# A change to a kernel

A Trainium2 kernel in raw Bass. Each change is traced through the code before it is run; then its result is given, and at the end why.

## The inputs

The reference program's inputs, by name, type and shape:

~~~text
x: float32 [8, 112, 256]
ctx_1024: float32 [8, 375, 256]
mask_1xSxS2_ik0: int32 [1, 112, 375]
mask_BxSxS2_ik1: int32 [8, 112, 375]
g_xattn: float32 [4]
g_ffn: float32 [4]
L0_xattn_qkv_w: float32 [768, 256]
L0_xattn_qkv_b: float32 [768]
L0_xattn_sa_out_w: float32 [256, 256]
L0_xattn_sa_out_b: float32 [256]
L0_xattn_in_proj_w: float32 [768, 256]
L0_xattn_in_proj_b: float32 [768]
L0_xattn_mha_out_w: float32 [256, 256]
L0_xattn_mha_out_b: float32 [256]
L0_xattn_lin1_w: float32 [1024, 256]
L0_xattn_lin1_b: float32 [1024]
L0_xattn_lin2_w: float32 [256, 1024]
L0_xattn_lin2_b: float32 [256]
L0_xattn_ln1_g: float32 [256]
L0_xattn_ln1_b: float32 [256]
L0_xattn_ln2_g: float32 [256]
L0_xattn_ln2_b: float32 [256]
L0_xattn_ln3_g: float32 [256]
L0_xattn_ln3_b: float32 [256]
L0_ffn_W_r: float32 [256, 256]
L0_ffn_W_k: float32 [256, 256]
L0_ffn_W_v: float32 [256, 256]
L0_ffn_mu_r: float32 [256]
L0_ffn_mu_k: float32 [256]
L1_xattn_Wq: float32 [256, 128]
L1_xattn_bq: float32 [128]
L1_xattn_Wk: float32 [256, 128]
L1_xattn_bk: float32 [128]
L1_xattn_Wv: float32 [256, 128]
L1_xattn_bv: float32 [128]
L1_xattn_Wo: float32 [128, 256]
L1_xattn_bo: float32 [256]
L1_ffn_gate_w: float32 [16, 256]
L1_ffn_Wg: float32 [16, 512, 256]
L1_ffn_Wu: float32 [16, 512, 256]
L1_ffn_Wd: float32 [16, 256, 512]
L1_ffn_Ws_g: float32 [512, 256]
L1_ffn_Ws_u: float32 [512, 256]
L1_ffn_Ws_d: float32 [256, 512]
L2_xattn_Wq: float32 [256, 256]
L2_xattn_bq: float32 [256]
L2_xattn_Wk: float32 [256, 256]
L2_xattn_bk: float32 [256]
L2_xattn_Wv: float32 [256, 256]
L2_xattn_bv: float32 [256]
L2_xattn_Wo: float32 [256, 256]
L2_xattn_bo: float32 [256]
L2_ffn_ln1_w: float32 [2, 256]
L2_ffn_ln1_b: float32 [2, 256]
L2_ffn_ln2_w: float32 [2, 256]
L2_ffn_ln2_b: float32 [2, 256]
L2_ffn_wq: float32 [2, 256, 256]
L2_ffn_wk: float32 [2, 256, 256]
L2_ffn_wv: float32 [2, 256, 256]
L2_ffn_wo: float32 [2, 256, 256]
L2_ffn_bq: float32 [2, 256]
L2_ffn_bk: float32 [2, 256]
L2_ffn_bv: float32 [2, 256]
L2_ffn_bo: float32 [2, 256]
L2_ffn_gate_w: float32 [2, 256, 8]
L2_ffn_gate_b: float32 [2, 8]
L2_ffn_e_w1: float32 [2, 8, 256, 1024]
L2_ffn_e_b1: float32 [2, 8, 1024]
L2_ffn_e_w2: float32 [2, 8, 1024, 256]
L2_ffn_e_b2: float32 [2, 8, 256]
L3_xattn_w_q: float32 [256, 1024]
L3_xattn_w_k: float32 [256, 1024]
L3_xattn_w_v: float32 [256, 1024]
L3_xattn_w_o: float32 [1024, 256]
L3_ffn_w_gate: float32 [1024, 256]
L3_ffn_w_up: float32 [1024, 256]
L3_ffn_w_down: float32 [256, 1024]
~~~

## The kernel

This version passes the check below. Parts that the changes do not touch are left out, as marked.

~~~python
from contextlib import ExitStack
import numpy as np
import concourse.bass as bass
from concourse import mybir
F32 = mybir.dt.float32
BF16 = mybir.dt.bfloat16
I32 = mybir.dt.int32
U32 = mybir.dt.uint32
ALU = mybir.AluOpType
ACT = mybir.ActivationFunctionType
AX_X = mybir.AxisListType.X
B, T, C = 8, 112, 256
S2 = 375
P = 128
KC = C // P
LANES = 4
ITERS = B // LANES
# ... lines 18 to 34 left out
ROUND = 1.5 * 2.0 ** 23
# ... lines 36 to 41 left out
class Signal:
    def __init__(self, sem, base, times, lanes):
        self.sem, self.base, self.times, self.lanes = sem, base, times, lanes
    def at(self, it, r=0, j=0):
        return self.sem, it * (self.times * self.lanes) + (self.base + r * self.lanes + j + 1)
ONCE = ("rinv_ready", "rinv_spread", "rinv_out", "rinv_T", "o_T", "probs_turned", "probs_T", "probs_rest_T",
        "probs_used")
def phase_signals(known, make, turns, one, lanes, times):
    signals = {}
    for name, n in times.items():
# ... lines 52 to 56 left out
        sem, base = known[name]
# ... lines 58 to 60 left out
class Attention:
    def __init__(self, tiles, heads, d, keys, key_tiles, wq, wk, wv, bq=None, bk=None, bv=None,
# ... lines 63 to 69 left out
        self.group = 2 if self.whole_pairs else 1
        self.steps = heads // self.group
        self.stay = 2 if self.paired and not self.whole_pairs else 1
        self.wq, self.wk, self.wv, self.bq, self.bk, self.bv = wq, wk, wv, bq, bk, bv
        self.mask, self.guard, self.scale = mask, guard, float(d) ** -0.5
# ... lines 75 to 77 left out
    def rows(self, s, j):
        n = self.strip_of(s, j)
        return slice(n * self.strip, (n + 1) * self.strip)
# ... lines 81 to 85 left out
def flamingo(nc, A, out):
    ctx = ExitStack()
    with ctx:
        def sb(name, shape, dt=F32):
            return ctx.enter_context(nc.sbuf_tensor(name, shape, dt))
# ... lines 91 to 93 left out
        def phase(turns, one=(), lanes=LANES, **times):
            return phase_signals(known, make, turns, one, lanes, times)
# ... lines 96 to 117 left out
        rowmin = sb("rowmin", [T, LANES, 4])
        rowsum = sb("rowsum", [T, LANES, 8])
        rinv = sb("rinv", [T, LANES, 8])
        parity = sb("head_parity", [P, 2])
        parity_q = sb("head_parity_scaled", [P, 2])
        parity_row = sb("column_parity", [P, 2, P])
        omu = sb("one_minus_mu", [P, 4])
        norm0 = sb("norm_columns_l0", [P, 4, KC])
        normf = sb("norm_columns_f", [P, 8, KC])
        one_col = sb("one_column", [P, 1])
        zero_col = sb("zero_column", [P, 1])
        iota8 = sb("expert_number", [T, E2])
        gate_b = sb("moe_gate_bias", [T, 2, E2])
        cw = sb("moe_weight", [T, B, TOP2])
        gsm = sb("gate_small", [T, 8, LANES, E2])
        gix = sb("gate_index", [T, LANES, E2], U32)
        ids = sb("seq_experts", [T, B, TOP2], I32)
        b1q = sb("moe_b1", [P, SEQ_SLOTS, FF // P])
        tok_slot = sb("token_slots", [T, PAIRS], U32)
        tok_ids = sb("chunk_experts", [1, MAX_TURNS * TOK_SLOTS + 1], I32)
# ... lines 138 to 143 stand in the diff
        region1 = sb("region1", [P, 8720])
        stream = sb("stream", [P, 8192])
        LB = 4864
        arena = sb("arena", [P, LANES * LB])
        at = {"n": 0}
        def cut(region, words, dt=F32):
            n = at["n"]
            at["n"] = n + words
            ap = region[:, n:n + words]
            return ap if dt == F32 else ap.bitcast(dt)
        def three(ap, k):
            return ap.rearrange("p (k n) -> p k n", k=k)
        w_sv, w_so = three(cut(region0, 512), 2), three(cut(region0, 512), 2)
        w_q0, w_k0, w_v0, w_o0 = (three(cut(region0, 512), 2) for _ in range(4))
        w_l1, w_l2 = three(cut(region0, 2048), 2), three(cut(region0, 2048), 8)
        w_r, w_k, w_v = (three(cut(region0, 512), 2) for _ in range(3))
        w_q1, w_k1, w_v1 = (three(cut(region0, 256), 2) for _ in range(3))
        w_o1 = three(cut(region0, 256), 1)
        assert at["n"] <= 9728
# ... lines 163 to 229 left out
        h_rows = [[w[0:T, :] for w in wide], [stream[0:T, n + j * FF:n + (j + 1) * FF] for j in range(LANES)]]
# ... lines 231 to 235 left out
        tinies = [tiny, three(arena[0:T, off["w"] + 1024:off["w"] + 1024 + 20 * LANES], 20)]
# ... lines 237 to 248 left out
        before = arena[0:T, LB + n:LB + n + T]
# ... lines 250 to 278 left out
        NORM_A, NORM_B, NORM_A2, NORM_B2 = range(4)
        def f_norms(l):
            return (0, 2, 4, 5) if l == 0 else (0, 1, 2, 3)
        def norm_counts(n, of_x=1):
            m = n - of_x
            return dict(stats_done=m, var_ready=m, veps_ready=2 * m, rstd_ready=2 * m, normed=n)
# ... lines 285 to 340 left out
        UNITS = 2 * LANES
        X_MAX_AT, X_ROUND_AT, H_MAX_AT = (0, 10), (4, 15), ((8, 9, 14, 19), (20, 21, 22, 23))
        p_l3f = phase(ITERS, one + ("tiny_done",), normed=1, rows_step=3, tiny_done=10, rounded=1,
                      quantized=2, turned=1, xq_ready=1, g_u_out=2, g_relu=2, g_sq=2, h_part=2,
                      q2_turned=1, q2T_ready=1, proj_out=1, x_added=1)
        (s_const, s_wl0, s_wl1, s_wl3, s_rows2, s_wf1, s_raw3, s_x, s_set, s_half,
# ... lines 347 to 370 left out
        def x_stats(v, u, group, ready=None):
            for j in range(LANES):
                if ready is not None:
                    wait_first(v, *ready(j))
                v.bn_stats(x_sums[:, j, :], x_at(group, j)).then_inc(s_xst, 1)
# ... lines 376 to 378 left out
            turn_of = bass.ds(group * LANES, LANES)
            wait_first(v, s_xvar, u * LANES + LANES)
            v.tensor_copy(x_mean[:, turn_of], x_mv[:, :, 0])
            v.tensor_scalar(x_veps[:, turn_of], x_mv[:, :, 1], EPS, None, ALU.add).then_inc(s_xveps, 1)
        def x_rstds(g, u, group):
            turn_of = bass.ds(group * LANES, LANES)
            wait_first(g, s_xveps, u + 1)
            g.tensor_tensor(x_rstd[:, turn_of], x_veps[:, turn_of], minus_half[0:T, :], ALU.pow).then_inc(s_xrstd, 1)
        def x_norm(v, k, p, it, dst):
            wait_first(v, s_xrstd, it + (use[k] + 1))
            for j in range(LANES):
                b = it * LANES + j
                v.tensor_scalar(dst(j), x_at(it, j), x_mean[:, bass.ds(b, 1)], x_rstd[:, bass.ds(b, 1)],
                                ALU.subtract, ALU.mult).then_inc(p["normed"].sem, 1)
        def x_stats_ahead(v, k, p, it):
            x_stats(v, it + (use[k] + 1), (ITERS - 1) - it, lambda j: p["x_added"].at(it - 1, 0, j))
        def norm_stats(v, p, it, r, src, ready=None):
# ... lines 396 to 403 left out
        def norm_rstd(g, p, it, r):
            for h in range(2):
                wait_first(g, *p["var_ready"].at(it, r, 2 * h + 1))
                of = slice(2 * h, 2 * h + 2)
                g.tensor_scalar(veps[:, of], mv[:, of, 1], EPS, None, ALU.add).then_inc(p["veps_ready"].sem, 1)
                g.wait_ge(*p["veps_ready"].at(it, 2 * r + h))
                g.tensor_tensor(rstd[:, of], veps[:, of], minus_half[0:T, of], ALU.pow).then_inc(p["rstd_ready"].sem, 1)
        def norm_apply(v, p, it, r, src, dst):
            for j in range(LANES):
                if j % 2 == 0:
                    v.wait_ge(*p["rstd_ready"].at(it, 2 * r + j // 2))
                v.tensor_scalar(dst(j), src(j), mv[:, j, 0:1], rstd[:, j:j + 1], ALU.subtract,
                                ALU.mult).then_inc(p["normed"].sem, 1)
# ... lines 417 to 419 left out
        def turn(pe, p, it, r, rn, src, idle=0, free=None):
            keep_busy(pe, bank_t[3], idle)
            for j in range(LANES):
                if free is not None:
                    pe.wait_ge(*free(j))
                pe.wait_ge(*p["normed"].at(it, rn, j))
                for c in range(KC):
                    last = pe.transpose(bank_t[j][:, c * T:(c + 1) * T], src[j][:, c * P:(c + 1) * P],
                                        ident[0:T, 0:T])
                last.then_inc(p["turned"].sem, 1)
# ... lines 430 to 433 left out
        def keep_turned_affine(act, p, it, r, g, b):
            for j in range(LANES):
                act.wait_ge(*p["turned"].at(it, r, j))
                for c in range(KC):
                    last = act.activation(xT[j][:, c, :], bank_t[j][:, c * T:(c + 1) * T], ACT.Identity,
                                          bias=b[:, c:c + 1], scale=g[:, c:c + 1])
# ... lines 440 to 442 left out
        def keep_second(act, p, it, g, b):
            for j in range(LANES):
                act.wait_ge(*p["turned"].at(it, 1, 3 if j == 2 else j))
                for c in range(KC):
                    last = act.activation(h2w[j][:, it, c * T:(c + 1) * T], turned_second(j, c), ACT.Identity,
                                          bias=b[:, c:c + 1], scale=g[:, c:c + 1])
# ... lines 449 to 458 left out
        def attend_tensor(pe, a, p, it, rx, keys_of, keys_ready, onto=None):
            def keys_queries(m, j):
                f = slice(m * P, (m + 1) * P)
# ... lines 462 to 471 left out
            def values_of(m, j):
                f = slice(m * P, (m + 1) * P)
# ... lines 474 to 476 left out
                for t in range(a.key_tiles):
                    ks = slice(t * a.key_w, (t + 1) * a.key_w)
# ... lines 479 to 481 left out
            def scores_of(r):
                m, s = r // a.steps, r % a.steps
                for j in range(LANES):
# ... lines 485 to 494 left out
                    pe.matmul(bank_s[j][0:T, 0:a.group * a.keys], lhs, rhs, start=True, stop=True)\
                        .then_inc(p["scores"].sem, 1)
            def turn_probs(r):
# ... lines 498 to 505 left out
                for j in range(LANES):
                    pe.wait_ge(*p["probs"].at(it, r, j))
                    for i in range(a.group * a.key_tiles):
# ... lines 509 to 512 left out
            def outputs_of(r):
# ... lines 514 to 520 left out
                n = a.group * a.key_tiles
                for first in range(0, LANES, a.strips):
                    for i in range(n):
                        for j in range(first, min(first + a.strips, LANES)):
# ... lines 525 to 583 left out
        def attend_vector(v, a, p, it, between=None):
            def keep_q(m, j):
                ps, b = bank_s[j][:, Q_AT:Q_AT + T], None if a.bq is None else col(a.bq, m)
                if a.whole_pairs:
                    v.wait_ge(*p["kq_out"].at(it, m, j))
                    for e in range(2):
                        v.tensor_scalar(split[j][:, e, :], bank_s[j][:, 0:T], col(a.bk, m), parity[:, e:e + 1],
                                        ALU.add, ALU.mult)
                else:
                    v.wait_ge(*p["k_ready"].at(it, m, j))
                if b is None:
                    last = v.tensor_scalar(qT[j][:, 0, :], ps, -a.scale, None, ALU.mult)
                elif a.paired and not a.whole_pairs:
                    for e in range(2):
                        last = v.tensor_scalar(split[j][:, e, :], ps, b, a.q_rows[:, e:e + 1], ALU.add, ALU.mult)
                else:
                    last = v.tensor_scalar(qT[j][:, 0, :], ps, b, -a.scale, ALU.add, ALU.mult)
                last.then_inc(p["q_ready"].sem, 1)
            def keep_v(m, j):
# ... lines 603 to 607 left out
                else:
                    bv = a.bv[0:a.key_w, m * P:(m + 1) * P].unsqueeze(1).broadcast_to([a.key_w, a.key_tiles, P])
                    last = v.tensor_tensor(vd, vs, bv, ALU.add)
                last.then_inc(p["v_ready"].sem, 1)
            def mask_and_min(r):
                if r >= 2:
                    wait_first(v, *p["probs_turned"].at(it, r - 2))
                for j in range(LANES):
                    wait_first(v, *p["scores"].at(it, r, j))
                    for i in range(a.group):
                        ks, n = slice(i * a.keys, (i + 1) * a.keys), r % 2 * 2 + i
                        last = nc.vector.tensor_tensor_reduce(
                            out=a.masked(r, j)[0:T, ks], in0=bank_s[j][0:T, ks], in1=a.mask(j), scale=1.0,
                            scalar=3.0e38, op0=ALU.add, op1=ALU.min, accum_out=rowmin[:, j, n:n + 1])
# ... lines 622 to 677 left out
        def attend_scalar(act, a, p, it):
            def keep_k(m, j):
# ... lines 680 to 684 left out
                else:
                    last = act.activation(kT[j][:, 0:a.keys], bank_s[j][:, 0:a.keys], ACT.Identity,
                                          bias=col(a.bk, m))
                last.then_inc(p["k_ready"].sem, 1)
            def exps(r, j):
                act.wait_ge(*p["rowmin_ready"].at(it, r, j))
                for i in range(a.group):
                    ks, h, n = slice(i * a.keys, (i + 1) * a.keys), a.head(r % a.steps, j, i), r % 2 * 2 + i
                    e = a.masked(r, j)[0:T, ks]
                    last = act.activation(e, e, ACT.Exp, bias=rowmin[:, j, n:n + 1], scale=-1.0,
# ... lines 695 to 732 left out
        def attend_gpsimd(g, a, p, it, between=None):
# ... lines 734 to 756 left out
        def project_out(pe, p, it, r, w, ready, onto=False, stop=True):
# ... lines 758 to 766 left out
        def add_gated(v, p, it, src, gate, ready):
            for j in range(LANES):
                v.wait_ge(*ready(j))
                v.scalar_tensor_tensor(x_at(it, j), src(j), gates[0:T, gate:gate + 1], x_at(it, j), ALU.mult,
                                       ALU.add).then_inc(p["x_added"].sem, 1)
# ... lines 772 to 806 left out
        end = {k: (v.sem, v.base + n) for k, (v, n) in {
            "l0x": (p_l0x["x_added"], B), "l0f": (p_l0f["x_added"], B), "l1x": (p_l1x["x_added"], B),
            "sh": (p_sh["added"], B), "l2x": (p_l2x["x_added"], B), "l3x": (p_l3x["x_added"], B),
            "l3f": (p_l3f["x_added"], B), "f0": (p_f[0]["acc_ready"], B), "f1": (p_f[1]["acc_ready"], B),
# ... lines 811 to 813 left out
        def _(sp):
# ... lines 815 to 933 left out
                    if n == 2:
                        sp.wait_ge(*p_f[1]["g_out"].at(ITERS - 1, 0, LANES - 1))
                    if n >= SEQ_SLOTS:
                        sp.wait_ge(*p_m[1]["e_out"].at(0, n - SEQ_SLOTS))
                    if 2 <= n < SEQ_SLOTS:
                        sp.wait_ge(s_qw[n - 1], 48)
                    seq_expert(it, r)
            for j in range(LANES):
                context("l3", 0, j, p_m[1]["gu_out"].at(0, 2 * (SEQ_ITEMS + TOP2 * (j + 1)) - 1))
            for j in range(LANES):
                context("l3", 1, j, p_l3x["v_out"].at(0, a3.tiles - 1, j))
            for it in range(ITERS):
                for j in range(LANES):
                    sp.wait_ge(*p_l3f["x_added"].at(it, 0, j))
                    b = it * LANES + j
                    load(out[b], X[:, b, :], s_out)
            sp.wait_ge(s_out, 16 * B)
        @block.gpsimd
        def _(g):
# ... lines 953 to 959 stand in the diff
                        x_rstds(g, it + (use[name] + 1), (ITERS - 1) - it)
                    for r in range(before):
                        norm_rstd(g, p, it, r)
                    if a is not None:
                        attend_gpsimd(g, a, p, it)
                    for r in range(before, before + after):
                        norm_rstd(g, p, it, r)
            x_rstds(g, use["l0x"], 0)
            for it in range(ITERS):
                p = p_l0x
                x_rstds(g, it + (use["l0x"] + 1), (ITERS - 1) - it)
                norm_rstd(g, p, it, 0)
                g.wait_ge(s_const, 16 * 5)
                for n, name in enumerate(("ln3_g", "ln3_b")):
                    g.tensor_scalar(made[:, n, :], row(name), gates[0:T, 0:1], None, ALU.mult)                        .then_inc(p["rows_made"].sem, 1)
                g.tensor_tensor(made[:, 2, :], row("ln2_b"), row("lin2_b"), ALU.add).then_inc(p["rows_made"].sem, 1)
                g.wait_ge(*p["rows_made"].at(it, 2))
                for j in range(LANES):
                    g.tensor_tensor(x_at(it, j), x_at(it, j), made[:, 1, :], ALU.add).then_inc(p["x_shifted"].sem, 1)
                attend_gpsimd(g, a0, p, it)
                norm_rstd(g, p, it, 1)
                for j in range(LANES):
                    g.wait_ge(*p["normed"].at(it, 2, j))
                    g.tensor_tensor(xa[j], xn[j], row("ln2_g"), ALU.mult).then_inc(p["residual"].sem, 1)
                for j in range(LANES):
                    g.wait_ge(*p["residual"].at(it, 0, j))
                    g.tensor_tensor(xa[j], xa[j], made[:, 2, :], ALU.add).then_inc(p["residual"].sem, 1)
                norm_rstd(g, p, it, 2)
            chain(p_l0f, 0, name="l0f")
            chain(p_l1x, 0, a1, name="l1x")
            x_rstds(g, use["rt"] + 1, 1)
            x_rstds(g, use["l2x"], 0)
            g.wait_ge(s_set, 4)
            def rstds_twice(group):
                of, n = slice(group * LANES, (group + 1) * LANES), 3 + 5 * group
                a, b = tiny[:, 15, :], tiny[:, 18, :]
                g.wait_ge(s_xrstd, use["f0"] + group + 1)
                g.tensor_tensor(a, x_rstd[:, of], x_rstd[:, of], ALU.mult).then_inc(s_half, 1)
                g.wait_ge(s_half, n + 1)
                g.tensor_tensor(b, a, x_mv[:, :, 1], ALU.mult).then_inc(s_half, 1)
                g.wait_ge(s_half, n + 2)
                g.tensor_scalar(a, b, EPS, None, ALU.add).then_inc(s_half, 1)
                g.wait_ge(s_half, n + 3)
                g.tensor_tensor(b, a, minus_half[0:T, :], ALU.pow).then_inc(s_half, 1)
                g.wait_ge(s_half, n + 4)
                g.tensor_tensor(tiny[:, 16 + group, :], b, x_rstd[:, of], ALU.mult).then_inc(s_half, 1)
            p = p_l2x
            x_rstds(g, use["l2x"] + 1, 1)
            attend_gpsimd(g, a2, p, 0)
            x_rstds(g, use["l2x"] + 2, 0)
            rstds_twice(0)
            attend_gpsimd(g, a2, p, 1)
            x_rstds(g, use["f0"] + 1, 1)
            rstds_twice(1)
            p = p_f[0]
            for it in range(ITERS):
                attend_gpsimd(g, af[0], p, it)
# ... lines 1017 to 1019 left out
            g.wait_ge(*p["normed"].at(0, f_norms(0)[NORM_B2], LANES - 1))
# ... lines 1021 to 1058 left out
            norm_rstd(g, p, 0, NORM_A)
# ... lines 1060 to 1065 left out
            for i in range(3):
                g.tensor_scalar(raw3[i], raw3[i], wabs[:, 2, i:i + 1], ROUND, ALU.mult, ALU.add).then_inc(s_tern, 1)
            for i in range(3):
                g.wait_ge(s_tern, i + 1)
                g.tensor_scalar(raw3[i], raw3[i], -ROUND, 1.0, ALU.add, ALU.min).then_inc(s_tern, 1)
# ... lines 1071 to 1079 left out
        def _(act):
# ... lines 1081 to 1090 left out
            for it in range(ITERS):
# ... lines 1092 to 1097 left out
                for j in range(LANES):
                    act.wait_ge(*p["hid"].at(it, 0, j))
                    for m in range(0, 4):
                        last = act.activation(OT[j][:, m, :], bank_s[j][:, m * T:(m + 1) * T], ACT.Relu,
                                              bias=col("lin1_b", m))
                    last.then_inc(p["hid_a"].sem, 1)
            for it in range(ITERS):
                p = p_l0f
                for h in range(2):
                    act.wait_ge(*p["turned"].at(it, 0, 2 * h + 1))
                    for i in range(4):
                        last = act.activation(pair_of(h, off["e"] + i * T + 1, T - 1),
                                              psum[:, 4 + 2 * h:6 + 2 * h, i % 2 * T:i % 2 * T + T - 1], ACT.Identity,
                                              scale=omu[:, i:i + 1])
# ... lines 1112 to 1122 left out
            for it in range(ITERS):
# ... lines 1124 to 1129 left out
                for j in range(LANES):
                    act.wait_ge(*p["lmax"].at(it, 0, j))
                    act.activation(score[:, it * LANES + j, :], bank_s[j][0:T, 0:E1], ACT.Exp,
                                   bias=rsc[:, 0, j:j + 1], accum_out=rsc[:, 1, j:j + 1]).then_inc(p["lexp"].sem, 1)
# ... lines 1134 to 1175 left out
            def seq_gelu(n):
                if n >= 2:
                    act.wait_ge(*p_m[1]["e_out"].at(0, n - 2))
                for m in range(8):
                    if m % 4 == 0:
                        act.wait_ge(*p_m[1]["gu_out"].at(0, 2 * n + m // 4))
                    last = act.activation(seq_hid(n % 2)[:, m * T:(m + 1) * T],
                                          bank[n % 2 * 2 + m // 4][:, m % 4 * T:(m % 4 + 1) * T],
                                          ACT.Gelu, bias=b1q[:, n % SEQ_SLOTS, m:m + 1])
                    if m % 4 == 3:
                        last.then_inc(p_m[1]["e_gelu"].sem, 1)
            for l in range(2):
                p = p_f[l]
                first2 = f_norms(l)[NORM_A2]
                for it in range(ITERS):
# ... lines 1191 to 1198 left out
                    for j in range(LANES):
                        wait_first(act, *p["normed"].at(0, first2 + it, j))
# ... lines 1201 to 1217 left out
                with act.Fori(0, turns) as it:
                    for r in range(TOK_SLOTS):
                        if r >= 2:
                            act.wait_ge(*p_m[0]["tok_y_out"].at(it, r - 2))
                        for m in range(8):
                            if m % 4 == 0:
                                act.wait_ge(*p_m[0]["tok_h_out"].at(it, 2 * r + m // 4))
                            last = act.activation(tok_hid[r % 2][:, m * P:(m + 1) * P],
                                                  bank[r % 2 * 2 + m // 4][:, m % 4 * P:(m % 4 + 1) * P],
                                                  ACT.Gelu, bias=b1q[:, r, m:m + 1])
                            if m % 4 == 3:
                                last.then_inc(p_m[0]["tok_gelu"].sem, 1)
            for it in range(ITERS):
                keep_turned(act, p_l3x, it, 0)
                attend_scalar(act, a3, p_l3x, it)
            p = p_l3f
            def relu_of(u):
                act.wait_ge(*p["g_u_out"].at(0, 0, u))
                act.activation(ga[u % 4], gate_bank[u % 3][0:T, :], ACT.Relu).then_inc(p["g_relu"].sem, 1)
# ... lines 1237 to 1242 stand in the diff
                    square_of(u - 1)
# ... lines 1244 to 1250 stand in the diff
            pe.wait_ge(s_set, 2)
            for e in range(2):
                last = pe.matmul(bank[0][:, e * P:(e + 1) * P], parity[:, e:e + 1].broadcast_to([P, P]), ident[:, :],
                                 start=True, stop=True)
            last.then_inc(s_wsum, 1)
            pe.wait_ge(s_wl0, 16 * 3)
            for m in range(KC):
                for c in range(KC):
                    last = pe.transpose(bank[1][:, (m * KC + c) * P:(m * KC + c + 1) * P], w_sv[:, c, m * P:(m + 1) * P],
                                        ident[:, :])
            last.then_inc(s_fold, 1)
            pe.wait_ge(s_folded, 2)
            for c in range(KC):
                for m in range(KC):
                    pe.matmul(bank[2][:, c * C:(c + 1) * C], sv_T[:, m * KC + c, :], w_so[:, m, :], start=(m == 0),
                              stop=False)
                last = pe.matmul(bank[2][:, c * C + c * P:c * C + (c + 1) * P], ident[:, :], ident[:, :], start=False,
                                 stop=True)
            last.then_inc(s_fold, 1)
# ... lines 1270 to 1281 left out
            pe.wait_ge(s_half, 3)
            turn_rows_of(bank[1], (ROWS.index("ln1_g"), ROWS.index("ln1_b"), ROWS.index("ln2_g"), ROWS.index("ln2_b")))
            for it in range(ITERS):
                p = p_l0x
                turn(pe, p, it, 0, 0, xn, 8)
# ... lines 1287 to 1295 left out
                turn(pe, p, it, 1, 1, xn, 14)
# ... lines 1297 to 1301 left out
                turn(pe, p, it, 2, 2, xn, 14)
# ... lines 1303 to 1311 left out
            for it in range(ITERS):
                p = p_l0f
                turn(pe, p, it, 0, 0, xn, 8)
# ... lines 1315 to 1325 left out
            for it in range(ITERS):
                p = p_l1x
                turn(pe, p, it, 0, 0, xn, 8)
# ... lines 1329 to 1333 left out
            for it in range(ITERS):
                for j in range(LANES):
                    pe.wait_ge(*p["normed"].at(it, 0, j))
# ... lines 1337 to 1412 left out
            for it in range(ITERS):
                p = p_l2x
                turn(pe, p, it, 0, 0, xn, 5)
# ... lines 1416 to 1454 left out
                pe.wait_ge(*p["e_gelu"].at(0, 2 * n + 1))
                matmuls(pe, bank[4 + n % 2][0:T, 0:C],
                        [(seq_hid(n % 2)[:, m * T:(m + 1) * T], w2[:, m, :]) for m in range(8)])\
                    .then_inc(p["e_out"].sem, 1)
            def turn_second(it):
                p = p_f[1]
                keep_busy(pe, bank_t[3], 14)
                for j in range(LANES):
                    pe.wait_ge(*p["normed"].at(0, NORM_A2 + it, j))
                    for c in range(KC):
                        last = pe.matmul(bank[7][:, j * KC + c:j * KC + c + 1], xn[j][:, c * P:(c + 1) * P],
                                         tiny[:, 14, 0:1], start=True, stop=True)
                last.then_inc(p["hmean_sum"].sem, 1)
                for j in range(LANES):
                    for c in range(KC):
                        last = pe.transpose(turned_second(j, c), xn[j][:, c * P:(c + 1) * P], ident[0:T, 0:T])
                    last.then_inc(p["turned"].sem, 1)
            for l in range(2):
                p, first, at_norm = p_f[l], (xn, y), f_norms(l)
# ... lines 1474 to 1480 stand in the diff
                                  lambda j: add_on(pe, j, row2(l, "bo"), more=accs[j][:, it, :]))
                    project_out(pe, p, it, 0, w_f[l][3], lambda j: p["o_T"].at(it, af[l].tiles - 1), onto=True)
                    if l == 1:
                        turn_second(it)
                        pe.wait_ge(*p["hmean_ready"].at(it))
                        for j in range(LANES):
                            last = matmuls(pe, bank[7][0:T, 256 + j * E2:256 + (j + 1) * E2],
                                           [(hmean[:, 1, j, c:c + 1].broadcast_to([P, T]), w_f[1][4][:, c, :])
                                            for c in range(KC)])
                        last.then_inc(p["g_out"].sem, LANES)
                        continue
                    turn(pe, p, it, 1, (at_norm[NORM_A2 + it]) - it * p["normed"].times, [h[:, it, :] for h in hrow], 14)
                    for j in range(LANES):
                        pe.wait_ge(*p["xT_ready"].at(it, 1, j))
                        matmuls(pe, bank_t[j][0:T, 2 * T:2 * T + E2],
                                [(xT[j][:, c, :], w_f[l][4][:, c, :]) for c in range(KC)]).then_inc(p["g_out"].sem, 1)
                pe.wait_ge(*p["acc_kept"].at(1, 0, LANES - 1))
                if l == 1:
                    items = ITERS * SEQ_ITEMS
# ... lines 1500 to 1570 left out
                pe.wait_ge(s_half, 3)
# ... lines 1572 to 1574 left out
            def turn_quantized(it):
                p = p_l3f
# ... lines 1577 to 1585 left out
            for it in range(ITERS):
                p = p_l3x
                turn(pe, p, it, 0, 0, xn if it else [a[:, 0, :] for a in accs], 12 if it else 0,
# ... lines 1589 to 1593 left out
            p = p_l3f
            def gate_up_of(u):
                it, j, h = u // UNITS, u % UNITS // 2, u % 2
# ... lines 1597 to 1623 left out
            for u in range(UNITS):
# ... lines 1625 to 1628 left out
            for u in range(UNITS, UNITS + 3):
                gate_up_of(u)
            turn_hidden(0, 0)
            gate_up_of(UNITS + 3)
            gate_up_of(UNITS + 4)
            down_of(0, 0)
            turn_hidden(0, 1)
            gate_up_of(UNITS + 5)
            gate_up_of(UNITS + 6)
            down_of(0, 1)
            turn_hidden(0, 2)
            gate_up_of(UNITS + 7)
# ... lines 1641 to 1643 left out
            pe.wait_ge(*p["h_part"].at(0, 0, UNITS + 5))
# ... lines 1645 to 1651 left out
        def _(v):
# ... lines 1653 to 1655 left out
            v.tensor_scalar(omu[:, :], col("mu_r", 0, 4), -1.0, 1.0, ALU.mult, ALU.add).then_inc(s_set, 1)
            v.tensor_reduce(parity[:, :], col("head_rows", 0, 8).rearrange("p (n k) -> p k n", k=2), AX_X, ALU.add)\
                .then_inc(s_set, 1)
            v.wait_ge(s_half, 3)
            v.wait_ge(s_set, 2)
            v.tensor_scalar(parity_q[:, :], parity[:, :], -a2.scale, None, ALU.mult).then_inc(s_set, 1)
# ... lines 1662 to 1665 left out
            for it in range(ITERS):
# ... lines 1667 to 1674 left out
                for j in range(LANES):
                    v.wait_ge(*p["hid"].at(it, 0, j))
                    for m in range(4, 8):
                        last = v.tensor_scalar(OT[j][:, m, :], bank_t[j][:, (m - 4) * T:(m - 3) * T],
                                               col("lin1_b", m), 0.0, ALU.add, ALU.max)
                    last.then_inc(p["hid_b"].sem, 1)
                def sums_of(h):
                    for j in range(2 * h, 2 * h + 2):
                        v.wait_ge(*p["proj_out"].at(it, 2, j))
                        v.wait_ge(*p["residual"].at(it, 1, j))
                        v.tensor_tensor(y[j], bank_s[j][0:T, 0:C], xa[j], ALU.add).then_inc(p["summed"].sem, 1)
# ... lines 1686 to 1690 left out
                def scaled_of(h):
                    for j in range(2 * h, 2 * h + 2):
                        v.wait_ge(*p["var_ready"].at(it, 2, j))
                        v.scalar_tensor_tensor(y[j], y[j], mv[:, j, 0:1], made[:, 0, :], ALU.subtract,
                                               ALU.mult).then_inc(p["normed"].sem, 1)
                def added_of(h):
                    v.wait_ge(*p["rstd_ready"].at(it, 4 + h))
                    for j in range(2 * h, 2 * h + 2):
                        v.wait_ge(*p["normed"].at(it, 3, j))
                        v.wait_ge(*p["x_shifted"].at(it, 0, j))
                        v.scalar_tensor_tensor(x_at(it, j), y[j], rstd[:, j:j + 1], x_at(it, j), ALU.mult,
                                               ALU.add).then_inc(p["x_added"].sem, 1)
# ... lines 1703 to 1712 left out
            for it in range(ITERS):
# ... lines 1714 to 1716 left out
                for h in range(2):
                    v.wait_ge(*p["mixed_prev"].at(it, h))
                    for i in range(4):
                        last = v.scalar_tensor_tensor(
                            pair_of(h, (off["q"] if i < 2 else off["p"]) + i % 2 * T, T),
                            psum[:, 4 + 2 * h:6 + 2 * h, i % 2 * T:(i % 2 + 1) * T], col("mu_r", i),
                            pair_of(h, off["e"] + i * T, T), ALU.mult, ALU.add)
# ... lines 1724 to 1787 left out
            for i in range(B // 2):
# ... lines 1789 to 1791 left out
                for s in range(2):
                    b = 2 * i + s
                    v.wait_ge(*p_sh["e_out"].at(i, 0, s))
                    v.scalar_tensor_tensor(X[:, b, :], bank[3 * s + 2][0:T, 0:C], gates[0:T, 5:6], X[:, b, :],
                                           ALU.mult, ALU.add).then_inc(p_sh["added"].sem, 1)
# ... lines 1797 to 1810 left out
            def gates_first(p, l, it):
                if l == 1:
                    v.wait_ge(*p["g_out"].at(it, 0, LANES - 1))
                    v.tensor_tensor(gsm[:, 0, :, :], three(bank[7][0:T, 256:256 + LANES * E2], LANES),
                                    gate_b[:, 1, :].unsqueeze(1).broadcast_to([T, LANES, E2]), ALU.add)\
                        .then_inc(p["g_val"].sem, LANES)
                for j in range(LANES if l == 0 else 0):
                    v.wait_ge(*p["g_out"].at(it, 0, j))
                    v.tensor_tensor(gsm[:, 0, j, :], bank_t[j][0:T, 2 * T:2 * T + E2], gate_b[:, l, :], ALU.add)\
# ... lines 1820 to 1833 left out
            def gates_second(p, l, it):
                of = slice(it * LANES, (it + 1) * LANES)
                v.wait_ge(*p["g_topf"].at(it))
                for k in range(TOP2):
                    chosen_k = picks_of[:, of, k, :] if l == 0 else gsm[:, 2 + k, :, :]
# ... lines 1839 to 1845 left out
                v.tensor_scalar(tiny[:, 2, :], tiny[:, 1, :], 1.0, None, ALU.add).then_inc(p["g_step"].sem, 1)
# ... lines 1847 to 1852 left out
                for k in range(TOP2):
                    chosen_k = picks_of[:, of, k, :] if l == 0 else gsm[:, 2 + k, :, :]
# ... lines 1855 to 1858 left out
                v.tensor_tensor(gsm[:, 4 + 2 * it, :, :], gsm[:, 2, :, :], gsm[:, 3, :, :], ALU.add)\
                    .then_inc(p["g_cw"].sem, 1)
                v.tensor_copy(cw[:, of, :], tiny[:, 3:3 + TOP2, :].rearrange("t k j -> t j k"))\
                    .then_inc(p["cw_spread"].sem, LANES)
            def add_tokens(it, j):
                v.wait_ge(s_yg[j], TOP2 * (it + 1) * 16)
                for k in range(TOP2):
                    if k:
                        v.wait_ge(s_tokadd, it * SEQ_ITEMS + TOP2 * j + 1)
                    v.scalar_tensor_tensor(accs[j][:, it, :], tok_got[:, it, j, k, :], cw[:, it * LANES + j, k:k + 1],
                                           accs[j][:, it, :], ALU.mult, ALU.add).then_inc(s_tokadd, 1)
            def acc(it):
                return lambda j: accs[j][:, it, :]
            def norm_of_tokens(p, it, add=False):
                for h in range(2):
                    for j in range(2 * h, 2 * h + 2):
                        if add:
                            add_tokens(it, j)
                        v.wait_ge(s_tokadd, it * SEQ_ITEMS + TOP2 * (j + 1))
                        v.bn_stats(stats[:, j, :], accs[j][:, it, :]).then_inc(p["stats_done"].sem, 1)
                    for j in range(2 * h, 2 * h + 2):
                        v.wait_ge(*p["stats_done"].at(0, it, j))
                        v.bn_aggr(mv[:, j, :], stats[:, j, :]).then_inc(p["var_ready"].sem, 1)
            def norm_twice(p, it, dst, lanes_of):
                v.wait_ge(s_half, 3 + 5 * (it + 1))
                for j in lanes_of:
                    b = it * LANES + j
                    v.tensor_scalar(dst[j], X[:, b, :], x_mean[:, b:b + 1], tiny[:, 16 + it, j:j + 1], ALU.subtract,
                                    ALU.mult).then_inc(p["normed"].sem, 1)
            def norm_once(p, it, lanes_of):
                for j in lanes_of:
                    b = it * LANES + j
                    v.tensor_scalar(accs[j][:, it, :], X[:, b, :], x_mean[:, b:b + 1], x_rstd[:, b:b + 1], ALU.subtract,
                                    ALU.mult).then_inc(p["normed"].sem, 1)
            def summed_out(j):
                return bank_s[j][0:T, 0:C]
            def second_norm(p, l, it, dst):
                n = it if l == 0 else NORM_A2 + it
                norm_stats(v, p, 0, n, summed_out, lambda j: p["proj_out"].at(it, 0, j))
                norm_apply(v, p, 0, n, summed_out, dst)
                if l == 1:
                    v.wait_ge(*p["hmean_sum"].at(it))
                    for c in range(KC):
                        last = v.tensor_scalar(hmean[:, 1, :, c], three(bank[7][:, 0:LANES * KC], LANES)[:, :, c],
                                               normf[:, 6, c:c + 1],
                                               normf[:, 7, c:c + 1], ALU.mult, ALU.add)
                    last.then_inc(p["hmean_ready"].sem, 1)
                gates_first(p, l, it)
            def add_pair(n):
# ... lines 1908 to 1913 left out
                v.scalar_tensor_tensor(dst, bank[4 + n % 2][0:T, 0:C], cw[:, it * LANES + j, k:k + 1], dst,
                                       ALU.mult, ALU.add).then_inc(p_m[1]["added"].sem, 1)
            def add_l2_ffn(it):
                for j in range(LANES):
                    b = it * LANES + j
                    v.wait_ge(*p_m[1]["added"].at(0, TOP2 * b + 1))
                    v.scalar_tensor_tensor(X[:, b, :], accs[j][:, it, :], gates[0:T, 6:7], X[:, b, :], ALU.mult,
                                           ALU.add).then_inc(s_gadd, 1)
            v.wait_ge(*end["l2x"])
            for l in range(2):
                p = p_f[l]
                v.wait_ge(s_rows2, 16 if l == 0 else 32)
                lanes_of = range(LANES)
                if l == 0:
                    norm_twice(p, 0, xn, lanes_of)
                    norm_once(p, 0, lanes_of)
# ... lines 1930 to 1932 left out
                else:
# ... lines 1934 to 1937 left out
                    norm_apply(v, p, 0, NORM_A, acc(0), lambda j: xn[j])
# ... lines 1939 to 1961 left out
                v.tensor_reduce(used, fill, AX_X, ALU.add).then_inc(s_route, 1)
# ... lines 1963 to 1971 left out
                v.tensor_reduce(idf[:, 0:n], held[:, 0:n, :], AX_X, ALU.add)
                v.tensor_reduce(idf[:, n:n + 1], held[:, n, 0:MAX_TURNS], AX_X, ALU.add).then_inc(s_tid, 1)
                v.wait_ge(s_route, 6)
                v.tensor_reduce(placef, place, AX_X, ALU.add).then_inc(s_route, 1)
# ... lines 1976 to 1981 left out
                with v.Fori(0, turns) as it:
                    p = p_m[0]
                    def keep_rows(r):
# ... lines 1985 to 1987 left out
                        for c in range(KC):
                            last = v.tensor_scalar(tok_xT[r % 2][:, c, :], bank[6 + r % 2][:, c * P:(c + 1) * P],
                                                   normf[:, 2, c:c + 1], normf[:, 3, c:c + 1], ALU.mult, ALU.add)
# ... lines 1991 to 2001 left out
                for i in range(3):
                    v.tensor_reduce(wabs[:, 0, i:i + 1], raw3[i], AX_X, ALU.add, apply_absolute_value=True)\
# ... lines 2004 to 2014 left out
            def normalize_x(it):
                x_norm(v, "l3f", p_l3f, it, lambda j: x_rows[it][j])
            def largest_x(it):
                for j in range(LANES):
                    v.wait_ge(*p_l3f["normed"].at(it, 0, j))
                    v.tensor_reduce(tinies[it][:, 0, j:j + 1], x_rows[it][j], AX_X, ALU.max, apply_absolute_value=True)\
                        .then_inc(p_l3f["rows_step"].sem, 1)
            def scale_x(it):
                t, done, first = tinies[it], p_l3f["tiny_done"], 5 * it
                v.wait_ge(*p_l3f["rows_step"].at(0, 0, X_MAX_AT[it] + LANES - 1))
                v.tensor_scalar(t[:, 1, :], t[:, 0, :], EPS, None, ALU.max).then_inc(done.sem, 1)
                v.wait_ge(*done.at(0, first))
                v.reciprocal(t[:, 2, :], t[:, 1, :]).then_inc(done.sem, 1)
                v.tensor_tensor(t[:, 6, :], t[:, 1, :], t[:, 1, :], ALU.mult).then_inc(done.sem, 1)
                v.wait_ge(*done.at(0, first + 1))
                v.tensor_scalar(t[:, 3, :], t[:, 2, :], 127.0, None, ALU.mult).then_inc(done.sem, 1)
                v.wait_ge(*done.at(0, first + 2))
                v.scalar_tensor_tensor(t[:, 7, :], t[:, 6, :], cube_scale[0:T, 1:2], t[:, 1, :], ALU.mult, ALU.mult)\
                    .then_inc(done.sem, 1)
            def round_x(it):
                v.wait_ge(*p_l3f["tiny_done"].at(0, 5 * it + 3))
                for j in range(LANES):
                    v.tensor_scalar(x_steps[it][j], x_rows[it][j], tinies[it][:, 3, j:j + 1], ROUND, ALU.mult, ALU.add)\
                        .then_inc(p_l3f["rows_step"].sem, 1)
            def quantize_x(it):
                for j in range(LANES):
                    v.wait_ge(*p_l3f["rows_step"].at(0, 0, X_ROUND_AT[it] + j))
                    if it:
                        v.wait_ge(*p_l3f["turned"].at(0, 0, j))
                    v.tensor_scalar(qx[j], x_steps[it][j], ROUND, 127.0, ALU.subtract, ALU.min)\
                        .then_inc(p_l3f["quantized"].sem, 1)
            def keep_quantized(it):
                for j in range(LANES):
                    v.wait_ge(*p_l3f["turned"].at(it, 0, LANES - 1))
                    v.tensor_scalar(xqT[j], three(turn_bank[:, j * 2 * T:(j + 1) * 2 * T], 2), -128.0, None, ALU.max)\
                        .then_inc(p_l3f["xq_ready"].sem, 1)
            def multiply(u):
                it, j, h = u // UNITS, u % UNITS // 2, u % 2
                v.wait_ge(*p_l3f["g_sq"].at(0, 0, u))
                v.tensor_tensor(h_rows[it][j][:, h * 512:(h + 1) * 512], ga[u % 4], up_bank[u % 3][0:T, :], ALU.mult)\
                    .then_inc(p_l3f["h_part"].sem, 1)
            def largest_hidden(it, j):
                v.wait_ge(*p_l3f["h_part"].at(0, 0, it * UNITS + 2 * j + 1))
                v.tensor_reduce(tinies[it][:, 8, j:j + 1], h_rows[it][j], AX_X, ALU.max, apply_absolute_value=True)\
                    .then_inc(p_l3f["rows_step"].sem, 1)
            def scale_hidden(it):
                t, done, first = tinies[it], p_l3f["tiny_done"], 10 + 5 * it
                v.wait_ge(*done.at(0, 5 * it + 4))
                v.wait_ge(*p_l3f["rows_step"].at(0, 0, H_MAX_AT[it][LANES - 1]))
                v.tensor_tensor(t[:, 9, :], t[:, 8, :], t[:, 7, :], ALU.mult).then_inc(done.sem, 1)
                v.wait_ge(*done.at(0, first))
                v.tensor_scalar(t[:, 10, :], t[:, 9, :], EPS, None, ALU.max).then_inc(done.sem, 1)
                v.wait_ge(*done.at(0, first + 1))
                v.reciprocal(t[:, 11, :], t[:, 10, :]).then_inc(done.sem, 1)
                v.tensor_scalar(t[:, 13, :], t[:, 10, :], 1.0 / 127.0, ffn_out_scale[0:T, 0:1], ALU.mult, ALU.mult)\
                    .then_inc(done.sem, 1)
# ... lines 2071 to 2081 stand in the diff
                    v.wait_ge(*p_l3f["q2_turned"].at(0, 0, j))
                v.tensor_scalar(hq[j], h_rows[it][j], ROUND, 127.0, ALU.subtract, ALU.min)\
                    .then_inc(p_l3f["quantized"].sem, 1)
            def keep_hidden(it, j):
                v.wait_ge(*p_l3f["q2_turned"].at(it, 0, j))
                if it:
                    v.wait_ge(*p_l3f["proj_out"].at(0, 0, j))
                v.tensor_scalar(hqT[j], three(turn_bank[:, 0:8 * T], 8), -128.0, None, ALU.max)\
                    .then_inc(p_l3f["q2T_ready"].sem, 1)
            def add_ffn(it, j):
                v.wait_ge(*p_l3f["proj_out"].at(it, 0, j))
                v.scalar_tensor_tensor(x_at(it, j), down_bank[0:T, 0:C], tinies[it][:, 13, j:j + 1], x_at(it, j), ALU.mult,
                                       ALU.add).then_inc(p_l3f["x_added"].sem, 1)
            v.wait_ge(s_gadd, B)
            for it in range(ITERS):
                p = p_l3x
                if it:
                    x_norm(v, "l3x", p, it, lambda j: xn[j])
                x_stats_ahead(v, "l3x", p, it)
                if it:
# ... lines 2102 to 2106 left out
                add_gated(v, p, it, lambda j: bank_s[j][0:T, 0:C], 3, lambda j: p["proj_out"].at(it, 0, j))
            p = p_l3f
            x_stats(v, use["l3f"] + 1, 1, lambda j: p_l3x["x_added"].at(ITERS - 1, 0, j))
            lanes_of = range(LANES)
            def hidden_pair(it, j):
                multiply(it * UNITS + 2 * j)
                multiply(it * UNITS + 2 * j + 1)
            hidden_pair(0, 0)
            largest_hidden(0, 0)
            hidden_pair(0, 1)
            normalize_x(1)
            largest_hidden(0, 1)
            hidden_pair(0, 2)
            largest_x(1)
            largest_hidden(0, 2)
            scale_x(1)
            hidden_pair(0, 3)
            round_x(1)
            largest_hidden(0, 3)
            quantize_x(1)
# ... lines 2127 to 2134 stand in the diff
            largest_hidden(1, 0)
            hidden_pair(1, 1)
            keep_hidden(0, 1)
            largest_hidden(1, 1)
            add_ffn(0, 0)
            hidden_pair(1, 2)
            keep_hidden(0, 2)
            largest_hidden(1, 2)
            add_ffn(0, 1)
            hidden_pair(1, 3)
            keep_hidden(0, 3)
# ... lines 2146 to 2157 stand in the diff
                    add_ffn(1, j - 1)
            add_ffn(1, LANES - 1)
def _lay_out(i):
    f = lambda n: np.asarray(i[n])
    tr = lambda a: np.ascontiguousarray(np.swapaxes(a, -1, -2))
    columns = lambda v: v.reshape(-1, P).T
    a = {"x": f("x"), "ctxT": np.ascontiguousarray(f("ctx_1024").transpose(2, 0, 1)),
         "mask1": f("mask_1xSxS2_ik0"), "mask2": f("mask_BxSxS2_ik1")}
    a["identity"] = np.eye(P, dtype=np.float32)
    a["iota"] = np.arange(P, dtype=np.float32).reshape(P, 1)
    a["iota8"] = np.arange(E2, dtype=np.float32)
    n = np.arange(T)
    a["before"] = (n[:, None] < n[None, :]).astype(np.float32)
    a["steps"] = np.concatenate([np.arange(MAX_TURNS * TOK_SLOTS), np.arange(MAX_TURNS) * TOK_SLOTS])\
        .astype(np.float32)[None]
    group, expert, e8 = np.arange(P) // E2, np.arange(P) % E2, np.arange(E2)
    same = expert[:, None] == expert[None, :]
    a["groups_before"] = (same & (group[:, None] < group[None, :])).astype(np.float32)
    a["of_expert"] = (expert[:, None] == e8[None, :]).astype(np.float32)
    a["chunks_before"] = np.float32(P) * (e8[:, None] < expert[None, :])
# ... lines 2178 to 2237 left out
~~~

## The check

Each version is built for the chip and then run in the instruction-level simulator with its race detector on. The run must end, and the outputs must be finite and agree with the reference within bounds. A version can fail by a data race, a semaphore race, a deadlock, NaN or inf, wrong values, a read of memory that it has not written, or a refusal by the build. The simulator fills memory that was never written with NaN and refuses most reads of bytes that still belong to an earlier tile.

## Change 1, to the kernel above

~~~diff
--- before.py
+++ after.py
@@ -138,6 +138,7 @@
         hmean = sb("h_mean", [P, 2, LANES, KC])
         tiny = sb("tiny", [T, 20, LANES])
         wabs = sb("weight_abs", [P, 3, 3])
+        round_col = sb("round_column", [P, 1])
         ffn_out_scale = sb("ffn_out_scale", [P, 1])
         cube_scale = sb("cube_scale", [P, 2])
         region0 = sb("region0", [P, 9728])
@@ -953,7 +954,8 @@
             g.memset(minus_half[:, :], -0.5).then_inc(s_half, 1)
             g.memset(one_col[:, :], 1.0).then_inc(s_half, 1)
             g.memset(zero_col[:, :], 0.0).then_inc(s_half, 1)
-            g.wait_ge(s_half, 3)
+            g.memset(round_col[:, :], ROUND).then_inc(s_half, 1)
+            g.wait_ge(s_half, 4)
             def chain(p, before, a=None, after=0, name=None):
                 for it in range(ITERS):
                     if name is not None:
@@ -1237,6 +1239,11 @@
             def square_of(u):
                 act.wait_ge(*p["g_relu"].at(0, 0, u))
                 act.activation(ga[u % 4], ga[u % 4], ACT.Square).then_inc(p["g_sq"].sem, 1)
+            def round_rows(it, j):
+                if j % 2 == 0:
+                    act.wait_ge(*p["tiny_done"].at(0, 10 + 5 * it + 4))
+                act.activation(h_rows[it][j], h_rows[it][j], ACT.Identity, bias=round_col[0:T, :],
+                               scale=tinies[it][:, 12, j:j + 1]).then_inc(p["rounded"].sem, 1)
             relu_of(0)
             for u in range(1, 2 * UNITS):
                 if u == UNITS:
@@ -1244,7 +1251,12 @@
                 relu_of(u)
                 if u != UNITS:
                     square_of(u - 1)
+                if u in (UNITS + 1, UNITS + 2):
+                    round_rows(0, 2 * (u - UNITS) - 2)
+                    round_rows(0, 2 * (u - UNITS) - 1)
             square_of(2 * UNITS - 1)
+            for j in range(LANES):
+                round_rows(1, j)
         @block.tensor
         def _(pe):
             pe.wait_ge(s_x, 16 * 4)
@@ -1474,7 +1486,7 @@
                 if l == 1:
                     pe.wait_ge(s_wf1, 80)
                 for it in range(ITERS):
-                    turn(pe, p, it, 0, (at_norm[NORM_A + it]) - it * p["normed"].times, first[it], 0 if it else 30,
+                    turn(pe, p, it, 0, (at_norm[NORM_A + it]) - it * p["normed"].times, first[it], 0 if it else ([8, 45][l]),
                          (lambda j: p["xT_ready"].at(0, 1, 3 if j == 2 else j) if l == 1 and j < 3
                           else p["g_val"].at(0, 0, j)) if it else None)
                     attend_tensor(pe, af[l], p, it, 0, lambda j: xT[j], None,
@@ -2071,11 +2083,6 @@
                 v.wait_ge(*done.at(0, first + 2))
                 v.scalar_tensor_tensor(t[:, 12, :], t[:, 11, :], 127.0, t[:, 7, :], ALU.mult, ALU.mult)\
                     .then_inc(done.sem, 1)
-            def round_hidden(it, j):
-                if j == 0:
-                    v.wait_ge(*p_l3f["tiny_done"].at(0, 10 + 5 * it + 4))
-                v.tensor_scalar(h_rows[it][j], h_rows[it][j], tinies[it][:, 12, j:j + 1], ROUND, ALU.mult, ALU.add)\
-                    .then_inc(p_l3f["rounded"].sem, 1)
             def quantize_hidden(it, j):
                 v.wait_ge(*p_l3f["rounded"].at(0, it, j))
                 if it:
@@ -2127,8 +2134,6 @@
             scale_hidden(0)
             keep_quantized(1)
             for j in lanes_of:
-                round_hidden(0, j)
-            for j in lanes_of:
                 quantize_hidden(0, j)
             hidden_pair(1, 0)
             keep_hidden(0, 0)
@@ -2146,12 +2151,9 @@
             largest_hidden(1, 3)
             add_ffn(0, 2)
             scale_hidden(1)
-            round_hidden(1, 0)
             add_ffn(0, 3)
-            for j in range(1, LANES):
-                round_hidden(1, j)
-                quantize_hidden(1, j - 1)
-            quantize_hidden(1, LANES - 1)
+            for j in lanes_of:
+                quantize_hidden(1, j)
             for j in lanes_of:
                 keep_hidden(1, j)
                 if j:
~~~

### Trace

1. The diff, hunk by hunk.
- Hunk 1 adds SBUF tensor `round_col`, `[P, 1]` fp32.
- Hunk 2 adds a GpSimd memset of `round_col` to `ROUND` with a fourth increment of `s_half`, and raises GpSimd's own wait from 3 to 4.
- Hunk 3 adds `round_rows` on ScalarE: in-place Identity on `h_rows[it][j]`, scale `tinies[it][:, 12, j:j + 1]`, bias `round_col[0:T, :]`; it waits on `tiny_done` and increments `rounded`.
- Hunk 4 calls it for `it` 0 at `u` = 9, 10, and for `it` 1 after the last `square_of`.
- Hunk 5 changes the `idle` count of `turn` from 30 to 8 (`l` 0) or 45 (`l` 1), used on `bank_t[3]`.
- Hunks 6 and 7 remove `round_hidden` and its calls for `it` 0.
- Hunk 8 removes its calls for `it` 1 and gathers the four `quantize_hidden(1, j)`.

2. Hunk 1. The growth is 4 bytes a partition plus any alignment. The allocation list is partly left out, so no total can be formed.

3. Hunk 2, GpSimd's start. The memsets give `s_half` 1 (`minus_half`), 2 (`one_col`), 3 (`zero_col`) and now 4 (`round_col`). `g.wait_ge(s_half, 4)` needs all four and closes GpSimd's own later reads. The printed lines show other users of this semaphore: `pe.wait_ge(s_half, 3)` twice, `v.wait_ge(s_half, 3)`, `rstds_twice` and `norm_twice`. The diff touches none of them.

4. The waits at 3. Before the change 3 was the total of the memsets, so it meant all three had finished. Now 3 is one short of the total. It means the first three only if the four memsets complete in issue order. The Trainium skill, GPSIMD Engine Reference, says each Q7 core is served in order and an instruction completes when all eight cores have finished. Each core does `zero_col` before `round_col`, which supports the third increment being that of `zero_col`. These waits are weaker but probably still hold. The readers behind them are partly left out.

5. `rstds_twice` counts from a fixed base: `n = ... 3 + 5 * group`. Each call adds five increments. Is the base still the value of `s_half` on entry? For group 0, `n` = 3, while `s_half` is now 4 on entry.
- `g.tensor_tensor(a, x_rstd[:, of], x_rstd[:, of], ALU.mult)` writes `a` = `tiny[:, 15, :]` and takes `s_half` to 5.
- `g.wait_ge(s_half, n + 1)` waits for 4. The `round_col` memset gave 4 at the start of the kernel, so the wait passes with no regard to the write of `a`.
- `g.tensor_tensor(b, a, x_mv[:, :, 1], ALU.mult)` then reads `a`. No semaphore ties it to the writer.
- The wait for `n + 2` = 5 is met by the first product, not by the write of `b` (6). `g.tensor_scalar(a, b, EPS, None, ALU.add)` reads `b` one step early.
- The waits for 6 and 7 fall one short in the same way, and the last instruction, which writes `tiny[:, 16, :]`, gives 9 where it gave 8.

6. Does program order on GpSimd save step 5? The same skill reference says a following Pool instruction is not held back until the earlier one completes, and that completion means the written data has landed. The code put a wait between each pair for that purpose, and each wait now names the instruction before the writer. A core reads only its own partitions here, so the values may come out right, but no semaphore orders the read after the write. This is a read-after-write on `tiny[:, 15, :]` left unordered on every schedule.

7. The cross-engine consumer does not depend on that question. `norm_twice` opens with `v.wait_ge(s_half, 3 + 5 * (it + 1))` and reads `tiny[:, 16 + it, j:j + 1]` as a scalar.
- `it` 0: the wait is for 8. The increments of group 0 are now 5, 6, 7, 8, 9. Value 8 comes from the `ALU.pow` instruction, and `tiny[:, 16, :]` is written by the instruction that gives 9.
- `it` 1: the wait is for 13. Group 1 gives 10 to 14, and `tiny[:, 17, :]` is written at 14.
Another path might order these. `v.wait_ge(*end["l2x"])` precedes `norm_twice(p, 0, ...)`, and `rstds_twice(0)` precedes `attend_gpsimd(g, a2, p, 1)`, whose body is left out; group 0 may be covered that way. `rstds_twice(1)` comes after that call, and the call site of `norm_twice` for `it` 1 is left out. On the printed lines the only wait for the write of `tiny[:, 17, :]` is one short.

8. Can anything hang on `s_half`? The final count rises from 13 to 14 and the highest printed wait is 13. Every wait is met, earlier than before, and each value still comes from one engine's sequence of increments.

9. Hunks 3 and 4, counts. `UNITS` = 8. At `u` = 9 the lanes are 0 and 1; at `u` = 10 they are 2 and 3. The increments of `rounded` come in the order (0,0..3), (1,0..3), as `p_l3f["rounded"].at(0, it, j)` expects. The wait `tiny_done.at(0, 10 + 5 * it + 4)` is the one the removed function used: base + 15 and base + 20, the write of `t[:, 12, :]`. That write follows the `rows_step` wait on the last `largest_hidden`, so VectorE's reads and writes of `h_rows[it]` are finished. Odd lanes rely on the wait made before the even lane.

10. A cycle between ScalarE and VectorE? ScalarE at `u` = 9 has done `relu_of(9)` and `square_of(8)` and waits for `scale_hidden(0)`, which of the units' products needs only `multiply(0..7)`. `relu_of(9)` needs TensorE's `gate_up_of(9)`, which comes before `turn_hidden(0, 0)` and needs `keep_quantized(1)`; VectorE issues that before `quantize_hidden(0, j)`. `relu_of(10)` needs `gate_up_of(10)` = `UNITS + 2`. With three `up_bank` slots, 10 reuses slot 1 of unit 7, already multiplied. So lanes 2 and 3 are rounded without `hidden_pair(1, 0)`. For `it` 1, `square_of(15)` precedes the wait, and `scale_hidden(1)` needs nothing later. The body of `gate_up_of` is left out; the printed order shows no cycle.

11. Operands of `round_rows`. The Trainium skill, ScalarE: Activation LUTs, gives scale and bias as per-partition pointers applied in one fused multiply-add. Both are fp32 SBUF columns on partitions 0 to 111. The single rounding differs from the removed two-step form only near ties. `round_col` is written at the start, and GpSimd's wait for 4 precedes its `s_xrstd` increments, on which the rows depend through VectorE.

12. Hunks 5 to 8. `keep_busy` is left out; only its count changes. The one wait removed, on `tiny_done`, moved to ScalarE. `add_ffn(1, j)` reads `tinies[1][:, 13]`, and reaches it through `rounded`, which follows the later increment of `tiny_done` from the same VectorE queue. `quantize_hidden` keeps its `rounded` and `q2_turned` waits.

13. Weighing. The move to ScalarE holds. The extra increment shifts every count on `s_half` after 3. First met is `rstds_twice(0)`, where the read of `tiny[:, 15, :]` has a wait already satisfied by a memset; behind it stands `norm_twice` on `tiny[:, 17, :]`. A report as a semaphore race at the waits for 3 is possible but less likely. The forecast is a data race.

Verdict before the run: it fails with a data race (chance of passing: 4 in 100).

### Result

The version failed with a data race.

~~~text
RaceCondition: Single-core race (core 0)
READ(tiny) without proper synchronization with prior op WRITE(tiny) which is Pool instruction #115, but this READ is only synchronized with Pool instructions through #114.
Prior Instruction I-1133 :  PL TensorTensor wait:S[x_rstd_ready]>=11 out=[dt.float32@tiny_set+60:[[80, 112], [1, 4]]] in=[dt.float32@x_rstd_set:[[8, 112], [1, 4]], dt.float32@x_rstd_set:[[8, 112], [1, 4]]] op=AluOpType.mult  update:S[constants_set]++1
Current Instruction I-1135 :  PL TensorTensor wait:S[constants_set]>=4 out=[dt.float32@tiny_set+72:[[80, 112], [1, 4]]] in=[dt.float32@tiny_set+60:[[80, 112], [1, 4]], dt.float32@x_mean_var_set+1:[[8, 112], [2, 4]]] op=AluOpType.mult  update:S[constants_set]++1
~~~

## Trying a fix

Step 5 found this: the read of tiny[:, 15, :] (offset 60) waits for constants_set>=4, met through Pool #114, while its writer is #115. The fourth memset increment shifted every count; removing it restores every user, norm_twice and left-out waits included, while an earlier memset keeps round_col covered.

~~~diff
--- before.py
+++ after.py
@@ -954,7 +954,7 @@
             g.memset(minus_half[:, :], -0.5).then_inc(s_half, 1)
             g.memset(one_col[:, :], 1.0).then_inc(s_half, 1)
+            g.memset(round_col[:, :], ROUND)
             g.memset(zero_col[:, :], 0.0).then_inc(s_half, 1)
-            g.memset(round_col[:, :], ROUND).then_inc(s_half, 1)
-            g.wait_ge(s_half, 4)
+            g.wait_ge(s_half, 3)
             def chain(p, before, a=None, after=0, name=None):
                 for it in range(ITERS):
~~~

The setup total is 3 again, so rstds_twice waits for 4 to 7 on its own products, and norm_twice waits for 8 and 13 on the final ones. The memset of round_col has no increment; the third increment, from the following Pool instruction, has to cover it. A remaining risk is a fault hidden behind the first, in the move of rounding to ScalarE or in the changed idle counts. Passing is likely. Chance of passing: 87 in 100.

The patched version passed the check.

The pass confirms the cure: `s_half` enters `rstds_twice(0)` at 3 again. Nothing of the change is given up, and `round_col` is covered in the simulator; the patched version was not run on a chip. "met through Pool #114" is wrong: the early `round_col` memset supplied 4, and #114 directly precedes the writer. "waits for 4 to 7" holds for group 0; group 1 waits for 9 to 12.

## Why change 1 failed

The rule comes from the message: a read needs synchronization that covers its writer, even on the same engine; here that is a wait or an explicit drain. Before the change, three memsets brought `s_half` to exactly the base in `3 + 5 * group`, so each wait named the instruction before it.

Harm on a chip is not settled. The Trainium skill, GPSIMD Engine Reference, reports stale reads where another core wrote the partitions, and both operands here start at partition 0. The short VectorE wait is a cross-engine gap unless left-out lines cover it.

The trace in hindsight. Step 5 decided it, with the pair that the message names; step 6 rightly refused program order as a guard. Its remark that each wait now names the instruction before the writer is false for the first wait, which the early `round_col` memset meets. Step 8 is wrong that every wait is met earlier than before: the waits for 3 are still met by the third memset.

The second fault, the short waits in step 7, is absent from the patched version, where 8 and 13 are again the counts of the writes that `norm_twice` reads; no run shows it alone. The doubt of step 4 does not arise in the patched version: it has three increments at the start again, so 3 is the total. The pass clears the move to ScalarE in steps 9 to 11 for the simulator. Steps 2, 4, 7, 10 and 12 rested partly on left-out lines and said so.

To carry over. When a change adds an increment to a semaphore that is counted in absolute values, list every wait on that semaphore on every engine, computed bases such as `3 + 5 * group` included, and check that each value is still produced by the instruction that writes what is read next, or by one that completes after it, as the increment of `zero_col` does for `round_col` in the patch.
